# Two-layer network of attention with expert gate, delta-rule attention with feed-forward gate

A Trainium2 kernel in Tile, and a series of changes to it. Each change is traced through the code, then its result is given.

Layer 0 walks 64 steps, eight batches of 512 tokens by eight head pairs, and computes causal attention on the tensor engine, with the projection `s` of batch b handed to `after` at step 8b + 11, or after the loop for batch 7. Before and between the steps `extra` runs the mixture of experts: routing and scatters into the DRAM tile `tab`, experts 0 to 7 at steps 28 to 35, and gathers from `tab2` into `gate` at steps 36 to 43. At step 47 all of `gate` passes through Silu; batches 0 to 4, parked in `x1` until then, are reloaded and released as `xin + s * gate`, while batches 5 to 7 are released directly by `after`. Layer 1 normalizes `x1`, runs delta-rule attention and a feed-forward stack, and `finish` adds their gated product to `x1`. The framework derives waits from the recorded accesses to each tile, in SBUF, PSUM and DRAM alike, and a slot is reused only after every accessor of its former tile.

## The inputs

The reference program's inputs, by name, type and shape:

~~~text
L0_attn_x: float32 [8, 512, 128]
L0_attn_Wq: float32 [128, 128]
L0_attn_Wk: float32 [128, 128]
L0_attn_Wv: float32 [128, 1024]
L0_attn_Wo: float32 [1024, 128]
L0_ffn_w_gate: float32 [128, 8]
L0_ffn_c_fc: float32 [8, 128, 384]
L0_ffn_c_proj: float32 [8, 192, 128]
L1_attn_Wq: float32 [128, 128]
L1_attn_Wk: float32 [128, 128]
L1_attn_Wv: float32 [128, 128]
L1_attn_Wb: float32 [4, 128]
L1_attn_Wdec: float32 [4, 128]
L1_attn_Wmix: float32 [4, 128]
L1_attn_mix_bias: float32 [4]
L1_attn_wq_conv: float32 [128, 4]
L1_attn_wk_conv: float32 [128, 4]
L1_attn_wv_conv: float32 [128, 4]
L1_attn_onorm_w: float32 [32]
L1_attn_Wo: float32 [128, 128]
L1_ffn_wqkv: float32 [2, 128, 1536]
L1_ffn_q_scale: float32 [2, 64]
L1_ffn_k_scale: float32 [2, 64]
L1_ffn_wo: float32 [2, 512, 128]
L1_ffn_ln_g: float32 [2, 128]
L1_ffn_ln_b: float32 [2, 128]
L1_ffn_w1: float32 [2, 128, 682]
L1_ffn_b1: float32 [2, 682]
L1_ffn_w2: float32 [2, 341, 128]
L1_ffn_b2: float32 [2, 128]
~~~

## The kernel

This version passes the check below. Parts that the changes do not touch are left out, as marked.

~~~python
from contextlib import ExitStack
import numpy as np
import concourse.bass as bass
import concourse.tile as tile
from concourse import mybir
from concourse.masks import make_identity
F32 = mybir.dt.float32
F32R = mybir.dt.float32r
BF16 = mybir.dt.bfloat16
I32 = mybir.dt.int32
AF = mybir.ActivationFunctionType
ALU = mybir.AluOpType
AX = mybir.AxisListType
PSUM = bass.MemoryType.PSUM
DRAM = bass.MemoryType.DRAM
P = 128
B, T, D = 8, 512, 128
N = B * T
NT = N // P
TPB = T // P
NEG = -1.0e30
def bc(ap, axis, n):
    u = ap.unsqueeze(axis)
    shape = list(u.shape)
    shape[axis] = n
    return u.to_broadcast(shape)
def strided(ap, dims):
    return bass.AP(tensor=ap.tensor, offset=ap.offset, ap=[list(ap.ap[0])] + [list(d) for d in dims])
def token_rows(ap, b):
    return ap[b * T : (b + 1) * T, :].rearrange("(t p) d -> p t d", p=P)
class Consts:
    def __init__(self, nc, pool):
        self.ident = pool.tile([P, P], F32, name="ident")
        make_identity(nc, self.ident)
        self.ones = pool.tile([P, P], F32, name="ones")
        nc.vector.memset(self.ones, 1.0)
def rsqrt(nc, pool, v, tag):
    r = pool.tile(list(v.shape), F32, name=f"rsq_{tag}", tag=f"rsq{len(v.shape)}")
    h = pool.tile(list(v.shape), F32, name=f"rsh_{tag}", tag=f"rsh{len(v.shape)}")
    nc.scalar.activation(r, v, AF.Sqrt)
    nc.vector.reciprocal(r, r)
    nc.vector.tensor_tensor(h, r, r, ALU.mult)
    nc.vector.tensor_tensor(h, h, v, ALU.mult)
    nc.vector.tensor_scalar(h, h, -0.5, 1.5, ALU.mult, ALU.add)
    nc.vector.tensor_tensor(v, r, h, ALU.mult)
def layernorm_tokens(nc, pool, src, dst, tiles, tag):
    n = len(tiles)
    t0 = tiles[0]
    st = pool.tile([P, n, nc.vector.BN_STATS_DIM], F32, name=f"lnst_{tag}", tag="lnst")
    mv = pool.tile([P, n, 2], F32, name=f"lnmv_{tag}", tag="lnmv")
    for k, t in enumerate(tiles):
        nc.vector.bn_stats(st[:, k, :], src[:, t, :])
        nc.vector.bn_aggr(mv[:, k, :], st[:, k, :])
    rs = pool.tile([P, n], F32, name=f"lnrs_{tag}", tag="lnrs")
    nc.vector.tensor_scalar(rs, mv[:, :, 1], 1e-5, None, ALU.add)
    rsqrt(nc, pool, rs, tag)
    for k, t in enumerate(tiles):
        nc.vector.tensor_scalar(dst[:, t, :], src[:, t, :], mv[:, k, 0:1], rs[:, k : k + 1], ALU.subtract, ALU.mult)
def moe_route(nc, pool, psum, cst, xn, xnT, w_gate, tab):
    E, CAP = 8, 512
    wg = pool.tile([P, E], F32, name="wg")
    nc.sync.dma_start(out=wg, in_=w_gate)
    lg_ps = psum.tile([P, NT, E], F32, name="lg_ps", tag="w")
    for t in range(NT):
        nc.tensor.matmul(lg_ps[:, t, :], lhsT=xnT[:, t * P : (t + 1) * P], rhs=wg, start=True, stop=True)
    lg = pool.tile([P, NT, E], F32, name="lg")
    nc.vector.tensor_copy(lg, lg_ps)
    mx = pool.tile([P, NT], F32, name="r_mx")
    nc.vector.tensor_reduce(mx, lg, AX.X, ALU.max)
    p = pool.tile([P, NT, E], F32, name="r_p")
    nc.vector.tensor_tensor(p, lg, bc(mx, 2, E), ALU.subtract)
    nc.scalar.activation(p, p, AF.Exp)
    sm = pool.tile([P, NT], F32, name="r_sm")
# ... lines 74 to 76 left out
    rank = pool.tile([P, NT, E], F32, name="r_rank")
    nc.vector.memset(rank, 0.0)
    tmp = pool.tile([P, NT, E], F32, name="r_tmp")
# ... lines 80 to 94 left out
    msk = pool.tile([P, NT, E], F32, name="r_msk")
    nc.vector.tensor_scalar(msk, rank, 2.0, None, ALU.is_lt)
    before = pool.tile([P, P], F32, name="before")
# ... lines 98 to 102 left out
    both = psum.tile([P, 2, NT, E], F32, name="pre_ps", tag="w")
# ... lines 104 to 106 left out
    cnt = pool.tile([P, NT, E], F32, name="r_cnt")
    nc.vector.tensor_copy(cnt, cnt_ps)
    inc = pool.tile([P, NT, E], F32, name="r_inc")
    for e in range(E):
        nc.vector.tensor_tensor_scan(inc[:, :, e], cst.ones[:, 0:NT], cnt[:, :, e], 0.0, ALU.mult, ALU.add)
    pos = pool.tile([P, NT, E], F32, name="r_pos")
# ... lines 113 to 117 left out
    base_i = pool.tile([P, E], I32, name="r_basei")
    nc.gpsimd.iota(base_i, [[CAP, E]], base=0, channel_multiplier=0)
    base = pool.tile([P, E], F32, name="r_base")
# ... lines 121 to 123 left out
    for k in range(2):
        nc.vector.tensor_scalar(msk, rank, float(k), None, ALU.is_equal)
        wk = pool.tile([P, NT], F32, name=f"r_w{k}")
        sl = pool.tile([P, NT], F32, name=f"r_slot{k}")
        vl = pool.tile([P, NT], F32, name=f"r_vl{k}")
# ... lines 129 to 131 left out
        off = pool.tile([P, NT], F32, name=f"r_off{k}")
        nc.vector.tensor_scalar(off, vl, -65536.0, 65536.0, ALU.mult, ALU.add)
        nc.vector.tensor_tensor(off, off, sl, ALU.add)
        si = pool.tile([P, NT], I32, name=f"r_si{k}")
        nc.vector.tensor_copy(si, off)
        nc.vector.tensor_tensor(sl, sl, vl, ALU.mult)
        gi = pool.tile([P, NT], I32, name=f"r_gi{k}")
# ... lines 139 to 141 left out
        for t in range(NT):
            nc.gpsimd.indirect_dma_start(
                out=tab[:],
                out_offset=bass.IndirectOffsetOnAxis(ap=si[:, t : t + 1], axis=0),
                in_=xn[:, t, :],
                in_offset=None,
                bounds_check=E * CAP - 1,
# ... lines 149 to 151 left out
def moe_experts(nc, pool, psum, cst, tab, tab2, c_fc, c_proj, experts):
    for e in experts:
        cfc = pool.tile([P, 384], F32, name=f"cfc{e}", tag="cfc")
        nc.sync.dma_start(out=cfc, in_=c_fc[e])
        cp0 = pool.tile([P, P], F32, name=f"cp0_{e}", tag="cp0")
        nc.sync.dma_start(out=cp0, in_=c_proj[e, 0:P, :])
        cp1 = pool.tile([64, P], F32, name=f"cp1_{e}", tag="cp1")
        nc.sync.dma_start(out=cp1, in_=c_proj[e, P:192, :])
        rows = slice(e * 512, (e + 1) * 512)
        xe = pool.tile([P, 4, P], F32, name=f"xe{e}", tag="xe")
        nc.gpsimd.dma_start(out=xe, in_=tab[rows, :].rearrange("(t p) d -> p t d", p=P))
        tp = psum.tile([P, 4, P], F32, name=f"xe_ps{e}", tag="w")
        for t in range(4):
            nc.tensor.transpose(tp[:, t, :], xe[:, t, :], cst.ident)
        xeT = pool.tile([P, 512], F32, name=f"xeT{e}", tag="xeT")
        nc.scalar.copy(xeT, tp.rearrange("p t d -> p (t d)"))
        ms = []
        for c0, n in ((0, P), (P, 64)):
            aps = psum.tile([P, 512], F32, name=f"ea{e}_{c0}", tag="w")
            nc.tensor.matmul(aps[:n], lhsT=cfc[:, c0 : c0 + n], rhs=xeT, start=True, stop=True)
            sa = pool.tile([P, 512], F32, name=f"esa{e}_{c0}", tag="esa")
            nc.scalar.activation(sa[:n], aps[:n], AF.Silu)
            gps = psum.tile([P, 512], F32, name=f"eg{e}_{c0}", tag="w")
            nc.tensor.matmul(gps[:n], lhsT=cfc[:, 192 + c0 : 192 + c0 + n], rhs=xeT, start=True, stop=True)
            m = pool.tile([P, 512], F32, name=f"em{e}_{c0}", tag=f"em{c0}")
            nc.vector.tensor_tensor(m[:n], gps[:n], sa[:n], ALU.mult)
            ms.append(m)
        ops = psum.tile([P, 4, P], F32, name=f"eo{e}", tag="w")
# ... lines 180 to 183 left out
        oe = pool.tile([P, 4, P], F32, name=f"oe{e}", tag="xe")
        nc.vector.tensor_copy(oe, ops)
        nc.gpsimd.dma_start(out=tab2[rows, :].rearrange("(t p) d -> p t d", p=P), in_=oe)
def moe_combine(nc, pool, tab2, wts, gidx, gate, groups):
    for q in groups:
        for t in range(4 * q, 4 * q + 4):
            gs = []
            for k in range(2):
                g = pool.tile([P, P], F32, name=f"g{k}_{t}", tag=f"g{k}")
                nc.gpsimd.indirect_dma_start(
                    out=g,
                    out_offset=None,
                    in_=tab2[:],
                    in_offset=bass.IndirectOffsetOnAxis(ap=gidx[k][:, t : t + 1], axis=0),
                )
                gs.append(g)
            nc.vector.tensor_scalar(gate[:, t, :], gs[0], wts[0][:, t : t + 1], None, ALU.mult)
            nc.vector.scalar_tensor_tensor(
                gate[:, t, :], gs[1], wts[1][:, t : t + 1], gate[:, t, :], ALU.mult, ALU.add
            )
class Attn0:
    def __init__(self, nc, ctx, tc, cst, wpool, dram, zeros, ones, Wq, Wk, Wv, Wo):
        self.nc, self.cst = nc, cst
        self.wqk = wpool.tile([P, 2, P], F32, name="wqk0")
        nc.sync.dma_start(out=self.wqk[:, 0, :], in_=Wq)
        nc.sync.dma_start(out=self.wqk[:, 1, :], in_=Wk)
        self.wv = wpool.tile([P, 1024], F32, name="wv0")
        self.wo = wpool.tile([P, 8, P], F32, name="wo0")
        nc.scalar.dma_start(out=self.wv, in_=Wv)
        for e in range(2):
            for G in range(2):
                nc.scalar.dma_start(
                    out=self.wo[64 * e : 64 * e + 64, 4 * G : 4 * G + 4, :],
                    in_=Wo.rearrange("(G e i d) n -> G e d i n", G=2, e=2, i=4)[G, e],
                )
        self.mask = wpool.tile([P, 512], BF16, name="mask0")
        nc.gpsimd.memset(self.mask, 0.0)
        nc.gpsimd.affine_select(
            out=self.mask[:, 384:512],
            in_=self.mask[:, 384:512],
            compare_op=ALU.is_ge,
            fill=NEG,
            base=0,
            pattern=[[-1, P]],
            channel_multiplier=1,
        )
        maskT = wpool.tile([P, P], F32, name="maskT0")
        nc.gpsimd.memset(maskT, 0.0)
        nc.gpsimd.affine_select(
            out=maskT,
            in_=maskT,
            compare_op=ALU.is_ge,
            fill=NEG,
            base=0,
            pattern=[[1, P]],
            channel_multiplier=-1,
        )
        self.maskT = wpool.tile([P, P], BF16, name="maskT0b")
        nc.vector.tensor_copy(self.maskT, maskT)
        self.identb = wpool.tile([P, P], BF16, name="ident0b")
        nc.vector.tensor_copy(self.identb, cst.ident)
        self.qk_d, self.m_d = [], []
        for n in range(2):
            m_d = dram.tile([2, 8, T], F32, name=f"m_d{n}")
            self.m_d.append(m_d)
            self.qk_d.append([])
            for m in range(2):
                d = dram.tile([P, 4, T], F32, name=f"qk_d{n}_{m}")
                nc.sync.dma_start(out=d[:, 3, :], in_=(zeros, ones)[m])
                self.qk_d[n].append(d)
        self.r_d = [dram.tile([2, 4 * T], F32, name=f"r_d{n}") for n in range(4)]
        self.vp = ctx.enter_context(tc.tile_pool(name="a0v", bufs=2))
        self.qk = ctx.enter_context(tc.tile_pool(name="a0qk", bufs=2))
        self.sk = ctx.enter_context(tc.tile_pool(name="a0sk", bufs=2))
        self.pt = ctx.enter_context(tc.tile_pool(name="a0pt", bufs=2))
        self.cx = ctx.enter_context(tc.tile_pool(name="a0cx", bufs=1))
        self.sm = ctx.enter_context(tc.tile_pool(name="a0sm", bufs=4))
        self.psm = ctx.enter_context(tc.tile_pool(name="a0psm", bufs=2, space=PSUM))
        self.pss = ctx.enter_context(tc.tile_pool(name="a0pss", bufs=3, space=PSUM))
        self.psc = ctx.enter_context(tc.tile_pool(name="a0psc", bufs=2, space=PSUM))
    def values(self, psum, xnT, b, hf):
        nc = self.nc
        vb = self.vp.tile([P, 4, 8, 65], F32, name=f"vb{b}_{hf}", tag="vb")
        nc.vector.memset(vb[:, :, :, 64:65], 1.0)
        for t in range(4):
            ps = psum.tile([P, 512], F32, name=f"v_ps{b}_{t}_{hf}", tag="w")
            nc.tensor.matmul(
                ps,
                lhsT=xnT[:, b * T + t * P : b * T + (t + 1) * P],
                rhs=self.wv[:, hf * 512 : (hf + 1) * 512],
                start=True,
                stop=True,
            )
            nc.scalar.copy(vb[:, t, :, 0:64], ps.rearrange("p (h d) -> p h d", d=64))
        return vb
    def stack(self, psum, xnT, b):
        nc = self.nc
        self.st = []
        for m in range(2):
            hl = self.qk.tile([P, 2, T], F32R, name=f"hl{b}_{m}", tag="hl")
            ps = psum.tile([P, T], F32, name=f"qk_ps{b}_{m}", tag="w")
# ... lines 285 to 291 left out
            s = self.sk.tile([P, 4, T], F32R, name=f"{'QK'[m]}S{b}", tag="QK"[m])
# ... lines 293 to 297 left out
    def maxima(self, b, g, st, mxs):
        nc = self.nc
        q, k = st
        for qb in range(4):
            w = (qb + 1) * P
            for i in range(4):
                rows = slice(32 * i, 32 * i + 32)
                s = self.psm.tile([P, 512], F32, name=f"s{b}_{g}_{qb}_{i}", tag="m")
                nc.tensor.matmul(
                    s[:, 0:w], lhsT=q[rows, g, qb * P : (qb + 1) * P], rhs=k[rows, g, 0:w], start=True, stop=True
                )
                jk = self.sm.tile([P, 512], BF16, name=f"jk{b}_{g}_{qb}_{i}", tag="jk", bufs=2)
# ... lines 310 to 320 left out
    def place_maxima(self, psum, b, hf, st, mxs):
        nc, cst = self.nc, self.cst
        ps = psum.tile([8, T], F32, name=f"m_ps{b}_{hf}", tag="w")
        for qb in range(4):
            nc.tensor.transpose(ps[:, qb * P : (qb + 1) * P], mxs[:, qb, :], cst.ident)
        mh = self.qk.tile([8, 2, T], F32R, name=f"mh{b}_{hf}", tag="hl")
# ... lines 327 to 335 left out
    PTC = (0, 512, 1024, 896)
    @staticmethod
    def head(hp, e):
        return 8 * (hp // 4) + hp % 4 + 4 * e
    def probs(self, b, hp, st):
        nc = self.nc
        q, k = st
        pt = self.pt.tile([P, 2, 1280], F32, name=f"pt{b}_{hp}", tag="pt")
        sc = float(8.0**-0.5)
        def block(s, c0, e, j):
            h = self.head(hp, e)
            g, i = h // 4, h % 4
            rows = slice(32 * i, 32 * i + 32)
            w = 512 - j * P
            nc.tensor.matmul(
                s[:, c0 : c0 + w], lhsT=k[rows, g, j * P : (j + 1) * P], rhs=q[rows, g, j * P : T],
                start=True, stop=False,
            )
            nc.tensor.matmul(s[:, c0 : c0 + P], lhsT=self.identb, rhs=self.maskT, start=False, stop=True)
        for e in range(2):
            for n, js in enumerate(((0,), (1, 3))):
                s = self.pss.tile([P, 512], F32, name=f"st{b}_{hp}_{e}_{n}", tag="s")
# ... lines 358 to 360 left out
        s = self.pss.tile([P, 2, 256], F32, name=f"st{b}_{hp}_2", tag="s")
# ... lines 362 to 365 left out
    def weigh(self, b, hp, pt, vb, U):
        nc = self.nc
        for e in range(2):
            h = self.head(hp, e)
            c = self.psc.tile([65, T], F32, name=f"c{b}_{h}", tag="c")
# ... lines 371 to 380 left out
    def normalize(self, b, quad, U):
# ... lines 382 to 384 left out
        rc = self.sm.tile([P, 16], F32, name=f"rc{b}_{quad}", tag="rc")
# ... lines 386 to 388 left out
        R = self.cx.tile([64, 4, T], F32, name=f"R{b}_{quad}", tag="R")
        nc.sync.dma_start(out=R, in_=d[1:2, :].rearrange("o (e t) -> o e t", e=4).to_broadcast([64, 4, T]))
        ctxT = self.cx.tile([P, 2, T], F32, name=f"ctxT{b}_{quad}", tag="ctxT", bufs=4)
# ... lines 392 to 397 left out
    def project(self, psum, b, ctx):
        nc = self.nc
        sps = self.psc.tile([P, 4, P], F32, name=f"so_ps{b}", tag="c")
# ... lines 401 to 409 left out
        s = self.cx.tile([P, 4, P], F32, name=f"s0_{b}", tag="s0", bufs=2)
        nc.vector.tensor_copy(s, sps)
        return s
    def run(self, psum, xnT, after, extra):
        steps = [(b, hp) for b in range(B) for hp in range(8)]
        sts, mx, vbs = {}, {}, {}
        def stack(b):
            sts[b] = self.stack(psum, xnT, b)
        def maxima(b, g):
            hf = g // 2
            if g % 2 == 0:
                mx[hf] = self.sm.tile([P, 4, 8], F32, name=f"mxs{b}_{hf}", tag="mxs", bufs=2)
            self.maxima(b, g, sts[b], mx[hf])
            if g % 2 == 1:
                self.place_maxima(psum, b, hf, sts[b], mx[hf])
        def values(b, hf):
            vbs[b, hf] = self.values(psum, xnT, b, hf)
        stack(0)
        for g in range(2):
            maxima(0, g)
        values(0, 0)
        ctx = []
        pt = self.probs(0, 0, sts[0])
        for g in range(2, 4):
            maxima(0, g)
        extra(-1)
        for n, (b, hp) in enumerate(steps):
            cur = pt
            if n + 1 < len(steps):
                b1, hp1 = steps[n + 1]
                pt = self.probs(b1, hp1, sts[b1])
            if hp == 1:
                values(b, 1)
            if hp == 0 and b > 0:
                maxima(b, 3)
            if b + 1 < B:
                if hp == 0:
                    stack(b + 1)
                if hp in (2, 4, 6):
                    maxima(b + 1, hp // 2 - 1)
                if hp == 5:
                    values(b + 1, 0)
            if hp % 2 == 0:
                U = self.cx.tile([65, 4, T], F32, name=f"U{b}_{hp}", tag="U", bufs=3)
            self.weigh(b, hp, cur, vbs[b, hp // 4], U)
            if hp % 2 == 1:
                ctx.append(self.normalize(b, hp // 2, U))
            if hp == 7:
                old, ctx = ctx, []
            extra(n)
            if hp == 3 and b > 0:
                after(b - 1, self.project(psum, b - 1, old))
        after(B - 1, self.project(psum, B - 1, old))
def layer0(nc, tc, cst, a, xin, x1, dram):
    with ExitStack() as ctx:
        big = ctx.enter_context(tc.tile_pool(name="l0big", bufs=1))
        psum = ctx.enter_context(tc.tile_pool(name="l0ps", bufs=1, space=PSUM))
        wp = ctx.enter_context(tc.tile_pool(name="l0w", bufs=1))
        rp = ctx.enter_context(tc.tile_pool(name="l0r", bufs=1))
        lp = ctx.enter_context(tc.tile_pool(name="l0ln", bufs=1))
        ep = ctx.enter_context(tc.tile_pool(name="l0e", bufs=1))
        gp = ctx.enter_context(tc.tile_pool(name="l0g", bufs=2))
        xn = big.tile([P, NT, D], F32, name="xn0")
        xnT = big.tile([P, N], F32, name="xnT0")
        zero = ep.tile([P, 4, P], F32, name="zero", tag="xe")
        nc.vector.memset(zero, 0.0)
        ones = ep.tile([P, T], F32, name="one", tag="xeT")
        nc.vector.memset(ones, 1.0)
        tab = dram.tile([4096, D], F32, name="tab")
        tab2 = dram.tile([4096, D], F32, name="tab2")
        for k in range(8):
            nc.gpsimd.dma_start(
                out=tab[k * 512 : (k + 1) * 512, :].rearrange("(p t) d -> p t d", p=P), in_=zero
            )
        for q in range(8):
            nc.sync.dma_start(out=xn[:, 4 * q : 4 * q + 4, :], in_=token_rows(xin, q))
# ... lines 486 to 489 left out
        def normalized(q0, q1):
            ts = list(range(4 * q0, 4 * q1))
            layernorm_tokens(nc, lp, xn, xn, ts, f"a{q0}")
            for q in range(q0, q1):
                ps = psum.tile([P, 4, P], F32, name=f"xnT_ps{q}", tag="w")
                for k in range(4):
                    nc.tensor.transpose(ps[:, k, :], xn[:, 4 * q + k, :], cst.ident)
                nc.scalar.copy(xnT[:, q * 512 : (q + 1) * 512], ps.rearrange("p k d -> p (k d)"))
        normalized(0, 1)
        gate = xn
        moe = {}
        def extra(n):
            if n == -1:
                normalized(1, 8)
                moe["r"] = moe_route(nc, rp, psum, cst, xn, xnT, a["L0_ffn_w_gate"], tab)
            elif 28 <= n < 36:
                moe_experts(nc, ep, psum, cst, tab, tab2, a["L0_ffn_c_fc"], a["L0_ffn_c_proj"], [n - 28])
            elif 36 <= n < 44:
                b = n - 36
                moe_combine(nc, gp, tab2, *moe["r"], gate, [b])
            elif n == 47:
                for k in range(4):
                    g = gate[:, 8 * k : 8 * k + 8, :]
                    nc.scalar.activation(g, g, AF.Silu)
                for b in range(5):
                    s = at.cx.tile([P, 4, P], F32, name=f"s0_{b}r", tag="s0", bufs=2)
                    nc.gpsimd.dma_start(out=s, in_=token_rows(x1, b))
                    release(b, s)
        def release(b, s):
            xr = gp.tile([P, 4, D], F32, name=f"xr{b}", tag="xr")
            nc.gpsimd.dma_start(out=xr, in_=token_rows(xin, b))
            nc.gpsimd.tensor_tensor(s, s, gate[:, 4 * b : 4 * b + 4, :], ALU.mult)
            nc.gpsimd.tensor_tensor(xr, xr, s, ALU.add)
            nc.gpsimd.dma_start(out=token_rows(x1, b), in_=xr)
        def after(b, s):
            if b < 5:
                nc.sync.dma_start(out=token_rows(x1, b), in_=s)
            else:
                release(b, s)
        at.run(psum, xnT, after, extra)
class Delta:
    def __init__(self, nc, wp, psum, cst, a):
        self.nc, self.cst = nc, cst
        self.w = wp.tile([P, 4, 392], F32, name="d_w")
        small = wp.tile([8, P], F32, name="d_small")
        nc.sync.dma_start(out=small[0:4, :], in_=a["L1_attn_Wb"])
        nc.sync.dma_start(out=small[4:8, :], in_=a["L1_attn_Wmix"])
        ps = psum.tile([P, 4, P], F32, name="dw_ps", tag="w")
        nc.tensor.transpose(ps[:, 0, 0:8], small, cst.ident[0:8, 0:8])
        nc.vector.tensor_copy(self.w[:, 3, 384:392], ps[:, 0, 0:8])
        wdec = wp.tile([4, P], F32, name="d_wdec")
        nc.sync.dma_start(out=wdec, in_=a["L1_attn_Wdec"])
        ps = psum.tile([P, 4, P], F32, name="dd_ps", tag="w")
        nc.tensor.transpose(ps[:, 0, 0:4], wdec, cst.ident[0:4, 0:4])
        self.wdec = wp.tile([P, 4, 32], F32, name="d_wdecT")
        nc.vector.tensor_copy(self.wdec, bc(ps[:, 0, 0:4], 2, 32))
        self.mixb = wp.tile([1, 4], F32, name="d_mixb")
        nc.sync.dma_start(out=self.mixb, in_=a["L1_attn_mix_bias"])
        for k, nm in enumerate("qkv"):
            nat = wp.tile([P, P], F32, name=f"d_nat{nm}", tag="d_nat", bufs=2)
            nc.sync.dma_start(out=nat, in_=a[f"L1_attn_W{nm}"])
            cw = wp.tile([P, 4], F32, name=f"d_cw{nm}", tag="d_cw", bufs=2)
            nc.sync.dma_start(out=cw, in_=a[f"L1_attn_w{nm}_conv"])
            ps = psum.tile([P, 4, P], F32, name=f"dw_ps{nm}", tag="w")
            for j in range(4):
                sc = wp.tile([P, P], F32, name=f"d_sc{nm}{j}", tag="d_sc", bufs=2)
                nc.vector.tensor_scalar(sc, nat, cw[:, j : j + 1], None, ALU.mult)
                nc.tensor.transpose(ps[:, j, :], sc, cst.ident)
            nc.vector.tensor_copy(self.w[:, :, k * P : (k + 1) * P], ps)
        nat = wp.tile([P, P], F32, name="d_nato", tag="d_nat", bufs=2)
        nc.sync.dma_start(out=nat, in_=a["L1_attn_Wo"])
        on = wp.tile([P, 1], F32, name="d_on")
        for h in range(4):
            nc.sync.dma_start(out=on[32 * h : 32 * h + 32, :], in_=a["L1_attn_onorm_w"])
        ps = psum.tile([P, 4, P], F32, name="dwo_ps", tag="w")
        nc.tensor.transpose(ps[:, 0, :], nat, cst.ident)
        self.wo = wp.tile([P, P], F32, name="d_wo")
        nc.vector.tensor_scalar(self.wo, ps[:, 0, :], on, None, ALU.mult)
        self.strict = wp.tile([P, 32], F32, name="d_strict")
        self.incl = wp.tile([P, 32], F32, name="d_incl")
        self.block = wp.tile([P, P], F32, name="d_block")
        nc.gpsimd.memset(self.strict, -1.0)
        nc.gpsimd.memset(self.incl, 1.0)
        nc.gpsimd.memset(self.block, 0.0)
        for c in range(4):
            q = slice(32 * c, 32 * c + 32)
            nc.gpsimd.affine_select(
                out=self.strict[q, :], in_=self.strict[q, :], compare_op=ALU.is_gt, fill=0.0, base=0,
                pattern=[[-1, 32]], channel_multiplier=1,
            )
            nc.gpsimd.affine_select(
                out=self.incl[q, :], in_=self.incl[q, :], compare_op=ALU.is_ge, fill=0.0, base=0,
                pattern=[[1, 32]], channel_multiplier=-1,
            )
            nc.gpsimd.memset(self.block[q, q], 1.0)
        self.zero = wp.tile([1, 512], F32, name="d_zero")
        nc.vector.memset(self.zero, 0.0)
    def group(self, tc, xp, g, s1T):
        nc, cst = self.nc, self.cst
        with ExitStack() as ctx:
            gp = ctx.enter_context(tc.tile_pool(name=f"dg{g}", bufs=1))
            self.gp = gp
            with ExitStack() as c1:
                self._prepare(tc, c1, xp, g)
            with ExitStack() as c2:
                self._scan(tc, c2, g, s1T)
    def _prepare(self, tc, ctx, xp, g):
        nc, cst, gp = self.nc, self.cst, self.gp
        sp = ctx.enter_context(tc.tile_pool(name=f"ds{g}", bufs=2))
        psum = ctx.enter_context(tc.tile_pool(name=f"dp{g}", bufs=3, space=PSUM))
        psa = ctx.enter_context(tc.tile_pool(name=f"dpa{g}", bufs=4, space=PSUM))
        qkv = gp.tile([P, 16, 384], F32, name=f"d_qkv{g}")
        bm = gp.tile([P, 16, 8], F32, name=f"d_bm{g}")
        ema = gp.tile([P, 4, 4, P], F32, name=f"d_ema{g}")
        vb = gp.tile([P, 4, 4, P], F32, name=f"d_vb{g}")
        qT = gp.tile([P, 4, T], F32, name=f"d_qT{g}")
        kT = gp.tile([P, 4, T], F32, name=f"d_kT{g}")
        kbT = gp.tile([P, 4, T], F32, name=f"d_kbT{g}")
        A2T = gp.tile([P, 64, 32], F32, name=f"d_A2T{g}")
        ss = sp.tile([P, 16, 8], F32, name=f"d_ss{g}", bufs=1)
        for bl in range(4):
            b = 4 * g + bl
            for t in range(4):
                bt = 4 * bl + t
                pr = psum.tile([P, 392], F32, name=f"d_pr{b}_{t}", tag="w")
# ... lines 615 to 624 left out
                sg = sp.tile([P, 384], F32, name=f"d_sg{b}_{t}", tag="sg")
# ... lines 626 to 629 left out
            sq = sp.tile([P, 4, 256], F32, name=f"d_sq{b}", tag="sq")
# ... lines 631 to 634 left out
            gps = psum.tile([P, T], F32, name=f"d_gps{b}", tag="w")
# ... lines 636 to 638 left out
            gam = sp.tile([P, T], F32, name=f"d_gam{b}", tag="gam")
            nc.scalar.activation(gam, gps, AF.Sigmoid)
            vps = psum.tile([P, T], F32, name=f"d_vps{b}", tag="w")
            for t in range(4):
                nc.tensor.transpose(vps[:, t * P : (t + 1) * P], qkv[:, 4 * bl + t, 256:384], cst.ident)
            vg = sp.tile([P, T], F32, name=f"d_vg{b}", tag="vg")
            nc.vector.scalar_tensor_tensor(vg, gam, 1.0, vps, ALU.subtract, ALU.mult)
            em = sp.tile([P, T], F32, name=f"d_em{b}", tag="em")
            nc.vector.tensor_tensor_scan(em, gam, vg, 0.0, ALU.mult, ALU.subtract)
            eps = psum.tile([P, 4, P], F32, name=f"d_eps{b}", tag="w")
# ... lines 649 to 659 left out
        for bl in range(4):
# ... lines 661 to 664 left out
            kb = sp.tile([P, 4, P], F32, name=f"d_kb{b}", tag="kb")
# ... lines 666 to 671 left out
            for dst, src in ((qT, qkv[:, four, 0:P]), (kT, qkv[:, four, P:256]), (kbT, kb)):
                ps = psum.tile([P, 4, P], F32, name=f"d_tps{b}", tag="w")
# ... lines 674 to 676 left out
        A = gp.tile([P, 64, 32], F32, name=f"d_A{g}", tag="TT")
        for dst, lt, rt, mask in ((A, kbT, kT, self.strict), (A2T, kT, qT, self.incl)):
            banks = [psa.tile([P, 16, 32], F32, name=f"d_aps{g}_{h}", tag="a") for h in range(4)]
# ... lines 680 to 694 left out
        Ap = sp.tile([P, 2, 32, 32], F32, name=f"d_Ap{g}", bufs=1)
        Tp = sp.tile([P, 2, 32, 32], F32, name=f"d_Tp{g}", bufs=1)
# ... lines 697 to 701 left out
        for i in range(1, 32):
            for s in range(2):
                pr = sp.tile([P, 1024], F32, name=f"d_fs{g}_{i}_{s}", tag="sq")
# ... lines 705 to 709 left out
        TT = gp.tile([P, 64, 32], F32, name=f"d_TT{g}", tag="TT")
# ... lines 711 to 714 left out
    def _scan(self, tc, ctx, g, s1T):
        nc, cst, gp = self.nc, self.cst, self.gp
        qkv, bm, ema, vb, qT, kbT, TT, A2T = self.t
        k_tok = qkv[:, :, P:256].rearrange("p (b t) d -> p b t d", b=4)
        mix = bm.rearrange("p (b t) e -> p b t e", b=4)
        TTv = TT.rearrange("p (h b t) i -> p h b t i", h=4, b=4)
        A2v = A2T.rearrange("p (h b t) i -> p h b t i", h=4, b=4)
        sp = ctx.enter_context(tc.tile_pool(name=f"dz{g}", bufs=2))
        ps1 = ctx.enter_context(tc.tile_pool(name=f"dz1{g}", bufs=1, space=PSUM))
        ps2 = ctx.enter_context(tc.tile_pool(name=f"dz2{g}", bufs=2, space=PSUM))
        S_ps = ps1.tile([P, 4, P], F32, name=f"d_S{g}")
# ... lines 726 to 733 left out
        S = sp.tile([P, 4, P], F32, name=f"d_Sb{g}", tag="S")
        nc.vector.memset(S, 0.0)
        o_all = sp.tile([P, 4, 4, P], F32, name=f"d_o{g}", bufs=1)
        ms = sp.tile([P, 4, 16], F32, name=f"d_ms{g}", bufs=1)
        for t in range(4):
            O = ps2.tile([P, 4, P], F32, name=f"d_O{g}_{t}", tag="O")
            for c in range(4):
                r = slice(32 * c, 32 * c + 32)
                cols = slice(t * P + 32 * c, t * P + 32 * c + 32)
                R_ps = ps2.tile([P, 4, P], F32, name=f"d_R{g}_{t}_{c}", tag="R")
                for b in range(4):
                    nc.tensor.matmul(R_ps[r, b, :], lhsT=kbT[:, b, cols], rhs=S[:, b, :], start=True, stop=True)
                R = sp.tile([P, 4, P], F32, name=f"d_Rs{g}_{t}_{c}", tag="Rs")
                nc.vector.tensor_tensor(R[r], vb[r, :, t, :], R_ps[r], ALU.subtract)
                U_ps = ps1.tile([P, 4, P], F32, name=f"d_U{g}_{t}_{c}", tag="U")
                for b in range(4):
# ... lines 750 to 754 left out
                U = sp.tile([P, 4, P], F32, name=f"d_Us{g}_{t}_{c}", tag="Us")
# ... lines 756 to 772 left out
                S = sp.tile([P, 4, P], F32, name=f"d_Sb{g}_{t}_{c}", tag="S")
                nc.vector.tensor_tensor(S, S_ps, bc(self.block, 1, 4), ALU.mult)
            dl = sp.tile([P, 4, P], F32, name=f"d_dl{g}_{t}", tag="dl")
# ... lines 776 to 779 left out
            sq = sp.tile([P, 4, P], F32, name=f"d_osq{g}_{t}", tag="osq")
# ... lines 781 to 788 left out
        for b in range(4):
            ps = ps2.tile([P, T], F32, name=f"d_oT{g}_{b}", tag="R")
            for t in range(4):
                nc.tensor.transpose(ps[:, t * P : (t + 1) * P], o_all[:, t, b, :], cst.ident)
            oT = sp.tile([P, T], F32, name=f"d_oTs{g}_{b}", tag="oT")
            nc.scalar.copy(oT, ps)
            wps = ps2.tile([P, T], F32, name=f"d_wo{g}_{b}", tag="O")
            nc.tensor.matmul(wps, lhsT=self.wo, rhs=oT, start=True, stop=True)
            nc.vector.tensor_copy(s1T[:, 4 * g + b, :], wps)
def transpose_normalized(nc, tc, cst, x1, xp):
    with ExitStack() as ctx:
        lp = ctx.enter_context(tc.tile_pool(name="t1", bufs=2))
        psum = ctx.enter_context(tc.tile_pool(name="t1ps", bufs=4, space=PSUM))
        nc.gpsimd.memset(xp[:, :, 0:3], 0.0)
        for b in range(B):
            x = lp.tile([P, 4, D], F32, name=f"x1_{b}", tag="x1")
            nc.sync.dma_start(out=x, in_=token_rows(x1, b))
            xn = lp.tile([P, 4, D], F32, name=f"xn1_{b}", tag="xn")
            layernorm_tokens(nc, lp, x, xn, list(range(4)), f"b{b}")
            ps = psum.tile([P, 4, P], F32, name=f"xp_ps{b}", tag="w")
            for t in range(4):
                nc.tensor.transpose(ps[:, t, :], xn[:, t, :], cst.ident)
            nc.scalar.copy(xp[:, b, 3 : 3 + T], ps.rearrange("p t d -> p (t d)"))
def layer1_attention(nc, tc, cst, a, xp, s1T):
    with ExitStack() as ctx:
        wp = ctx.enter_context(tc.tile_pool(name="dw", bufs=1))
        with tc.tile_pool(name="dwps", bufs=4, space=PSUM) as psum:
            dl = Delta(nc, wp, psum, cst, a)
        for g in range(2):
            dl.group(tc, xp, g, s1T)
HID = 341
HCH = ((0, P), (P, P), (2 * P, HID - 2 * P))
def rotary_tables():
    half = np.arange(0, 64, 2, dtype=np.float32)
    inv = np.float32(1.0) / np.float32(10000.0) ** (half / np.float32(64))
    t = np.arange(T, dtype=np.float32)
    fr = t[:, None] * inv[None, :]
    fr = np.concatenate([fr, fr], axis=-1).astype(np.float64)
    scale = ((half.astype(np.float64) + 25.6) / 89.6)[None, :] ** ((t - T // 2) / 32.0)[:, None].astype(np.float64)
    scale = np.concatenate([scale, scale], axis=-1)
    cos = np.cos(fr)
    sin = np.sin(fr)
    sin[:, :32] *= -1.0
    return np.stack([cos * scale, sin * scale, cos / scale, sin / scale]).astype(np.float32)
class Ffn:
    def __init__(self, nc, ctx, tc, cst, a):
        self.nc, self.cst, self.a = nc, cst, a
        self.cp = ctx.enter_context(tc.tile_pool(name="fc", bufs=1))
        self.wp = ctx.enter_context(tc.tile_pool(name="fw", bufs=1))
        self.bp = ctx.enter_context(tc.tile_pool(name="fb", bufs=2))
        self.sp = ctx.enter_context(tc.tile_pool(name="fs", bufs=2))
        self.tp = ctx.enter_context(tc.tile_pool(name="ft", bufs=4))
        self.psum = ctx.enter_context(tc.tile_pool(name="fps", bufs=2, space=PSUM))
        self.pss = ctx.enter_context(tc.tile_pool(name="fpss", bufs=3, space=PSUM))
        self.psp = ctx.enter_context(tc.tile_pool(name="fpsp", bufs=2, space=PSUM))
        self.pso = ctx.enter_context(tc.tile_pool(name="fpso", bufs=1, space=PSUM))
        self.rot = self.cp.tile([P, 4, 4, 64], F32, name="f_rot")
        nc.sync.dma_start(out=self.rot, in_=a["rotary"].rearrange("k (t p) d -> p k t d", p=P))
        self.band = self.cp.tile([P, 192], F32, name="f_band")
        nc.gpsimd.memset(self.band, 0.0)
        nc.gpsimd.affine_select(
            out=self.band, in_=self.band, compare_op=ALU.is_ge, fill=NEG, base=0, pattern=[[1, 192]],
            channel_multiplier=-1,
        )
        nc.gpsimd.affine_select(
            out=self.band, in_=self.band, compare_op=ALU.is_ge, fill=NEG, base=64, pattern=[[-1, 192]],
            channel_multiplier=1,
        )
        self.mean = self.cp.tile([P, P], F32, name="f_mean")
        nc.vector.memset(self.mean, 1.0 / D)
    def weights(self, l):
        nc, a, wp, cst = self.nc, self.a, self.wp, self.cst
        self.wqkv = wp.tile([P, 1536], F32, name=f"f_wqkv{l}", tag="wqkv")
        nc.sync.dma_start(out=self.wqkv, in_=a["L1_ffn_wqkv"][l])
        self.wo = wp.tile([P, 4, P], F32, name=f"f_wo{l}", tag="wo")
        nc.scalar.dma_start(out=self.wo, in_=a["L1_ffn_wo"][l].rearrange("(c p) d -> p c d", p=P))
        self.w1 = wp.tile([P, 2 * HID], F32, name=f"f_w1{l}", tag="w1")
        nc.sync.dma_start(out=self.w1, in_=a["L1_ffn_w1"][l])
        self.w2 = wp.tile([P, 3, P], F32, name=f"f_w2{l}", tag="w2")
        self.b1 = wp.tile([P, 6], F32, name=f"f_b1{l}", tag="b1")
# ... lines 869 to 875 left out
        cols = wp.tile([P, 3], F32, name=f"f_cols{l}", tag="cols")
# ... lines 877 to 879 left out
        for hf in range(2):
            for k, (c0, n) in enumerate(HCH):
                c1 = hf * HID + c0
                col = slice(3 * hf + k, 3 * hf + k + 1)
                ps = self.psum.tile([P, 1], F32, name=f"f_b1ps{l}_{hf}_{k}", tag="w")
                nc.tensor.matmul(ps[0:n, :], lhsT=self.w1[:, c1 : c1 + n], rhs=lb, start=True, stop=True)
                nc.vector.tensor_tensor(self.b1[0:n, col], self.b1[0:n, col], ps[0:n, :], ALU.add)
        qk = wp.tile([1, P], F32, name=f"f_qk{l}", tag="qk")
        nc.sync.dma_start(out=qk[:, 0:64], in_=a["L1_ffn_q_scale"][l])
        nc.sync.dma_start(out=qk[:, 64:128], in_=a["L1_ffn_k_scale"][l])
        ps = self.psum.tile([P, P], F32, name=f"f_qkps{l}", tag="w")
        nc.tensor.matmul(ps, lhsT=cst.ones[0:1, :], rhs=qk, start=True, stop=True)
        self.tab = wp.tile([P, 4, 4, 64], F32, name=f"f_tab{l}", tag="tab")
# ... lines 893 to 903 left out
    def add_residual(self, y, b, ps, bias=None):
        nc = self.nc
        for rows, c in ((slice(0, 64), 0), (slice(64, 128), 1)):
            d = y[rows, b, c : c + T]
            if bias is None:
                nc.vector.tensor_tensor(d, ps[rows, :], d, ALU.add)
            else:
                nc.vector.scalar_tensor_tensor(d, ps[rows, :], bias[rows, :], d, ALU.add, ALU.add)
# ... lines 912 to 923 left out
    def _project(self, y, l, b):
        nc, cst = self.nc, self.cst
        u = f"{l}_{b}"
        q = self.bp.tile([P, 4, 512], F32, name=f"f_q{u}", tag="q")
        k = self.bp.tile([P, 4, 512], F32, name=f"f_k{u}", tag="k")
        v = self.bp.tile([P, 4, 512], F32, name=f"f_v{u}", tag="v")
        ss = self.bp.tile([P, 2, 4, 8], F32, name=f"f_ss{u}", tag="ss")
        for t in range(4):
            h = y[:, b, t * P : (t + 1) * P]
            for m, dst in enumerate((q, k)):
                ps = self.psum.tile([P, 512], F32, name=f"f_p{u}_{t}_{m}", tag="w")
                nc.tensor.matmul(ps, lhsT=h, rhs=self.wqkv[:, 512 * m : 512 * m + 512], start=True, stop=True)
                sq = self.sp.tile([P, 512], F32, name=f"f_sq{u}_{t}_{m}", tag="sq")
# ... lines 937 to 939 left out
                rc = self.sp.tile([P, 8, 64], F32, name=f"f_rc{u}_{t}_{m}", tag="rc")
                rs = self.sp.tile([P, 8, 64], F32, name=f"f_rs{u}_{t}_{m}", tag="rs")
# ... lines 942 to 951 left out
            ps = self.psum.tile([P, 512], F32, name=f"f_pv{u}_{t}", tag="w")
# ... lines 953 to 956 left out
        rq = self.bp.tile([P, 4, 8], F32, name=f"f_rq{u}", tag="rq")
        nc.vector.tensor_scalar(rq, ss[:, 0], 8.0, None, ALU.mult)
        qT = self.bp.tile([P, 4, T], F32, name=f"f_qT{u}", tag="qT")
        kT = self.bp.tile([P, 4, T], F32, name=f"f_kT{u}", tag="kT")
        for t in range(4):
            k4 = k[:, t, :].rearrange("p (h d) -> p h d", d=64)
            nc.gpsimd.tensor_tensor(k4, k4, bc(ss[:, 1, t, :], 2, 64), ALU.mult)
            for src, dst in ((q, qT), (k, kT)):
                ps = self.psum.tile([P, 4, P], F32, name=f"f_tp{u}_{t}", tag="w")
# ... lines 966 to 969 left out
    def _scores(self, l, b, t):
# ... lines 971 to 975 left out
        mx = self.tp.tile([P, 8], F32, name=f"f_mx{u}_{t}", tag="mx")
        sm = self.tp.tile([P, 8], F32, name=f"f_sm{u}_{t}", tag="sm")
        pr = self.sp.tile([P, 8, 192], F32, name=f"f_pr{u}_{t}", tag="pr")
        for pp in range(2):
            for s in range(2):
                sps = self.pss.tile([P, 2, 192], F32, name=f"f_s{u}_{t}_{pp}_{s}", tag="s")
# ... lines 982 to 1003 left out
        nb = self.tp.tile([P, 8], F32, name=f"f_nb{u}_{t}", tag="nb")
# ... lines 1005 to 1015 left out
    def _values(self, y, l, b, t, scored):
# ... lines 1017 to 1020 left out
        if t == 0:
            self.oT = self.bp.tile([P, 4, T], F32, name=f"f_oT{u}", tag="oT", bufs=1)
        oT = self.oT
        nc.vector.reciprocal(sm, sm)
        ops = self.pso.tile([P, 8, 64], F32, name=f"f_o{u}_{t}", tag="o")
        for hf in range(2):
            own = self.psp.tile([P, 4, P], F32, name=f"f_own{u}_{t}_{hf}", tag="p")
            for i in range(4):
                nc.tensor.transpose(own[:, i, :], pr[:, 4 * hf + i, 64:192], cst.ident)
            pt = self.sp.tile([P, 4, P], F32, name=f"f_pt{u}_{t}_{hf}", tag="pt")
            nc.vector.tensor_copy(pt, own)
            if t > 0:
                prev = self.psp.tile([P, 4, P], F32, name=f"f_prev{u}_{t}_{hf}", tag="p")
                for i in range(4):
                    nc.tensor.transpose(prev[0:64, i, :], pr[:, 4 * hf + i, 0:64], cst.ident)
                pv = self.sp.tile([P, 4, P], F32, name=f"f_pp{u}_{t}_{hf}", tag="pp")
# ... lines 1037 to 1045 left out
        o = self.sp.tile([P, 8, 64], F32, name=f"f_os{u}_{t}", tag="os")
        nc.vector.tensor_tensor(o, ops, bc(sm, 2, 64), ALU.mult)
        ps = self.psum.tile([P, 4, P], F32, name=f"f_otp{u}_{t}", tag="w")
# ... lines 1049 to 1052 left out
        if t == 3:
            ps = self.psum.tile([P, T], F32, name=f"f_wops{u}", tag="w")
# ... lines 1055 to 1057 left out
    def feed_forward(self, y, l):
        nc, cst = self.nc, self.cst
        vps = self.pso.tile([P, NT], F32, name=f"f_var{l}", tag="o")
        halves = [self.bp.tile([P, 4, T], F32, name=f"f_hc{l}_{k}", tag="q") for k in range(2)]
        hcs = [halves[b // 4][:, b % 4, :] for b in range(B)]
        for b in range(B):
            h = y[:, b, 0:T]
            mps = self.psum.tile([P, T], F32, name=f"f_mps{l}_{b}", tag="w")
            nc.tensor.matmul(mps, lhsT=self.mean, rhs=h, start=True, stop=True)
            nc.vector.tensor_tensor(hcs[b], h, mps, ALU.subtract)
            sq = self.sp.tile([P, T], F32, name=f"f_hsq{l}_{b}", tag="sq")
# ... lines 1069 to 1074 left out
        rs = self.tp.tile([P, NT], F32, name=f"f_rstd{l}", tag="rstd", bufs=1)
        nc.vector.tensor_scalar(rs, vps, 1e-5, None, ALU.add)
        rsqrt(nc, self.tp, rs, f"fv{l}")
        for b in range(B):
            rps = self.psum.tile([P, T], F32, name=f"f_rps{l}_{b}", tag="w")
# ... lines 1080 to 1088 left out
            hn = self.sp.tile([P, T], F32, name=f"f_hn{l}_{b}", tag="os")
            nc.vector.scalar_tensor_tensor(hn, hcs[b], self.lg, rps, ALU.mult, ALU.mult)
            ms = []
            for k, (c0, n) in enumerate(HCH):
                gps = self.pss.tile([P, T], F32, name=f"f_g{l}_{b}_{k}", tag="s")
                nc.tensor.matmul(gps[0:n], lhsT=self.w1[:, HID + c0 : HID + c0 + n], rhs=hn, start=True, stop=True)
                gl = self.sp.tile([P, T], F32, name=f"f_gl{l}_{b}_{k}", tag="pp")
                nc.scalar.activation(gl[0:n], gps[0:n], AF.Gelu, bias=self.b1[0:n, 3 + k : 4 + k])
                aps = self.psp.tile([P, T], F32, name=f"f_a{l}_{b}_{k}", tag="p")
                nc.tensor.matmul(aps[0:n], lhsT=self.w1[:, c0 : c0 + n], rhs=hn, start=True, stop=True)
                m = self.sp.tile([P, T], F32, name=f"f_m{l}_{b}_{k}", tag=("rc", "rs", "pt")[k])
# ... lines 1100 to 1103 left out
            ps = self.psum.tile([P, T], F32, name=f"f_w2ps{l}_{b}", tag="w")
# ... lines 1105 to 1107 left out
def skew(nc, xp, y):
    nc.gpsimd.memset(y[64:128, :, 0:1], 0.0)
    nc.gpsimd.memset(y[0:64, :, T : T + 1], 0.0)
    for b in range(B):
        nc.vector.tensor_copy(y[0:64, b, 0:T], xp[0:64, b, 3 : 3 + T])
        nc.scalar.copy(y[64:128, b, 1 : T + 1], xp[64:128, b, 3 : 3 + T])
def layer1_ffn(nc, tc, cst, a, y):
    with ExitStack() as ctx:
        f = Ffn(nc, ctx, tc, cst, a)
        for l in range(2):
            f.weights(l)
            f.attention(y, l)
            f.feed_forward(y, l)
def finish(nc, tc, cst, x1, y, s1T, out):
    with ExitStack() as ctx:
        pool = ctx.enter_context(tc.tile_pool(name="fin", bufs=3))
        psum = ctx.enter_context(tc.tile_pool(name="finps", bufs=4, space=PSUM))
        for b in range(B):
            g = pool.tile([P, T + 1], F32, name=f"fin_g{b}", tag="g")
            nc.scalar.activation(g, y[:, b, :], AF.Silu)
            for rows, c in ((slice(0, 64), 0), (slice(64, 128), 1)):
                nc.vector.tensor_tensor(s1T[rows, b, :], s1T[rows, b, :], g[rows, c : c + T], ALU.mult)
            ps = psum.tile([P, 4, P], F32, name=f"fin_ps{b}", tag="w")
            for t in range(4):
                nc.tensor.transpose(ps[:, t, :], s1T[:, b, t * P : (t + 1) * P], cst.ident)
            o = pool.tile([P, 4, P], F32, name=f"fin_o{b}", tag="o")
            nc.sync.dma_start(out=o, in_=token_rows(x1, b))
            nc.vector.tensor_tensor(o, o, ps, ALU.add)
            nc.sync.dma_start(out=token_rows(out, b), in_=o)
def network(tc, out, a):
    nc = tc.nc
    with ExitStack() as ctx:
        cp = ctx.enter_context(tc.tile_pool(name="const", bufs=1))
        dram = ctx.enter_context(tc.tile_pool(name="dram", bufs=1, space=DRAM))
        xin = a["L0_attn_x"].rearrange("b t d -> (b t) d")
        x1 = dram.tile([N, D], F32, name="x1")
        cst = Consts(nc, cp)
        layer0(nc, tc, cst, a, xin, x1, dram)
        yp = ctx.enter_context(tc.tile_pool(name="resid", bufs=1))
        y = yp.tile([P, B, T + 1], F32, name="y")
        s1T = yp.tile([P, B, T], F32, name="s1T")
        with tc.tile_pool(name="xp", bufs=1) as xpp:
            xp = xpp.tile([P, B, T + 3], F32, name="xp")
            transpose_normalized(nc, tc, cst, x1, xp)
            skew(nc, xp, y)
            layer1_attention(nc, tc, cst, a, xp, s1T)
        layer1_ffn(nc, tc, cst, a, y)
        finish(nc, tc, cst, x1, y, s1T, out.rearrange("b t d -> (b t) d"))
_INS = [
    "L0_attn_x",
# ... lines 1158 to 1187 left out
_COLUMNS = {
# ... lines 1189 to 1197 left out
def kernel(**inputs):
# ... lines 1199 to 1207 left out
    for name, v in data.items():
        arrays[f"in_{name}_dram"] = v
        aps[name] = nc.dram_tensor(f"in_{name}_dram", v.shape, mybir.dt.from_np(v.dtype), kind="ExternalInput").ap()
    out = nc.dram_tensor("out_0_dram", (B, T, D), F32, kind="ExternalOutput").ap()
# ... lines 1212 to 1216 left out
~~~

## The check

Each version is built for the chip and then run in the instruction-level simulator with its race detector on. The run must end, and the outputs must be finite and agree with the reference within bounds. A version can fail by a data race (a PSUM bank conflict among them), a semaphore race, a deadlock, NaN or inf, wrong values, a read of memory that it has not written, or a refusal by the build. The simulator fills memory that was never written with NaN and refuses most reads of bytes that still belong to an earlier tile. Tile gives a tile its slot at its first write; tiles of one tag take their slots in the order in which the code first writes them, while other ready work may be reordered; a deadlock over slots is found when the kernel is built.

## Change 1, to the kernel above

~~~diff
--- before.py
+++ after.py
@@ -201,6 +201,8 @@
             nc.vector.scalar_tensor_tensor(
                 gate[:, t, :], gs[1], wts[1][:, t : t + 1], gate[:, t, :], ALU.mult, ALU.add
             )
+        g4 = gate[:, 4 * q : 4 * q + 4, :]
+        nc.scalar.activation(g4, g4, AF.Silu)
 class Attn0:
     def __init__(self, nc, ctx, tc, cst, wpool, dram, zeros, ones, Wq, Wk, Wv, Wo):
         self.nc, self.cst = nc, cst
@@ -507,11 +509,7 @@
             elif 36 <= n < 44:
                 b = n - 36
                 moe_combine(nc, gp, tab2, *moe["r"], gate, [b])
-            elif n == 47:
-                for k in range(4):
-                    g = gate[:, 8 * k : 8 * k + 8, :]
-                    nc.scalar.activation(g, g, AF.Silu)
-                for b in range(5):
+                if b < 4:
                     s = at.cx.tile([P, 4, P], F32, name=f"s0_{b}r", tag="s0", bufs=2)
                     nc.gpsimd.dma_start(out=s, in_=token_rows(x1, b))
                     release(b, s)
@@ -522,8 +520,8 @@
             nc.gpsimd.tensor_tensor(xr, xr, s, ALU.add)
             nc.gpsimd.dma_start(out=token_rows(x1, b), in_=xr)
         def after(b, s):
-            if b < 5:
-                nc.sync.dma_start(out=token_rows(x1, b), in_=s)
+            if b < 4:
+                nc.gpsimd.dma_start(out=token_rows(x1, b), in_=s)
             else:
                 release(b, s)
         at.run(psum, xnT, after, extra)
~~~

The change moves the Silu into `moe_combine`, reloads and releases batches 0 to 3 right after their combine, and has `after` release batch 4 directly and park batches 0 to 3 through gpsimd. Two things are to be checked: whether the parked rows of `x1` are written before each reload into `s`, and whether `gate` for batch 4 is combined and activated before `after` calls `release`.

`run` calls `after(b - 1, ...)` at hp 3 of batch b, which is step 8b + 3. Batches 0 to 3 are therefore parked at steps 11, 19, 27 and 35, and reloaded at steps 36 to 39. `x1` is a DRAM tile, and `token_rows(x1, b)` names the same 512 rows in the store and in the load, so the load carries a wait on the store's completion. Each new `s` takes one of the two "s0" slots only after every accessor of the slot's former tile, a parked `s` or an earlier reload. The store in `release` depends through `xr` and `s` on the reload, so it cannot overtake it.

`moe_combine` handles group 4 at step 40 and ends with `nc.scalar.activation(g4, g4, AF.Silu)`. `after` receives batch 4 at step 43, and its multiply on gpsimd waits for that activation. Groups 5 to 7 are activated at steps 41 to 43 and released at steps 51, 59 and after the loop. The whole-`gate` Silu is removed by the diff, so each tile passes through Silu once and each batch is released once.

Verdict: it passes the check.

Result: the version passed the check.

## Change 2, on top of change 1

~~~diff
--- before.py
+++ after.py
@@ -511,7 +511,7 @@
                 moe_combine(nc, gp, tab2, *moe["r"], gate, [b])
                 if b < 4:
                     s = at.cx.tile([P, 4, P], F32, name=f"s0_{b}r", tag="s0", bufs=2)
-                    nc.gpsimd.dma_start(out=s, in_=token_rows(x1, b))
+                    nc.sync.dma_start(out=s, in_=token_rows(x1, b))
                     release(b, s)
         def release(b, s):
             xr = gp.tile([P, 4, D], F32, name=f"xr{b}", tag="xr")
@@ -520,8 +520,8 @@
             nc.gpsimd.tensor_tensor(xr, xr, s, ALU.add)
             nc.gpsimd.dma_start(out=token_rows(x1, b), in_=xr)
         def after(b, s):
-            if b < 4:
-                nc.gpsimd.dma_start(out=token_rows(x1, b), in_=s)
+            if b < 5:
+                nc.sync.dma_start(out=token_rows(x1, b), in_=s)
             else:
                 release(b, s)
         at.run(psum, xnT, after, extra)
~~~

The change moves the parking store and the reload of `s` from gpsimd to sync and raises the bound in `after` from `b < 4` to `b < 5`. Two things are to be checked: whether every batch that `after` parks in `x1` is later reloaded and released, and whether each reload on the sync queue waits for the parking store of the same rows.

`after` is called for batch b at step 8b + 11 for b up to 6: batches 0 to 4 at steps 11, 19, 27, 35 and 43. With `if b < 5:` all five are now parked by `nc.sync.dma_start(out=token_rows(x1, b), in_=s)`. The reload stands under `if b < 4:` in the branch for steps 36 to 43, so only batches 0 to 3 are reloaded and released, at steps 36 to 39. Batch 4 passes that branch at step 40 with b = 4, which the condition excludes, and it is parked three steps later. Nothing in `extra` or `after` takes it up again: rows 2048 to 2559 of `x1` keep the bare projection `s`, with neither the factor `gate` nor the residual `xin`.

The sync queue is no order in itself: the Trainium skill, page "DMA: Bandwidth & Descriptors", says completion is not first-in first-out per issuing engine. The reload and the parking store name the same rows of a tracked DRAM tile, however, so the load waits for the store's completion semaphore. That place holds, and layer 1 and `finish` read an ungated batch 4.

Verdict: it gives wrong values.

Result: the version gave wrong values.

~~~text
output 0 (8, 512, 128): relative error 2.731e-01 (under 2e-2 is asked for); farthest at (4, 36, 68): 218.36358642578125 for 1236.4962158203125
~~~

## Change 3, on top of change 1

~~~diff
--- before.py
+++ after.py
@@ -159,7 +159,7 @@
         nc.sync.dma_start(out=cp1, in_=c_proj[e, P:192, :])
         rows = slice(e * 512, (e + 1) * 512)
         xe = pool.tile([P, 4, P], F32, name=f"xe{e}", tag="xe")
-        nc.gpsimd.dma_start(out=xe, in_=tab[rows, :].rearrange("(t p) d -> p t d", p=P))
+        nc.sync.dma_start(out=xe, in_=tab[rows, :].rearrange("(t p) d -> p t d", p=P))
         tp = psum.tile([P, 4, P], F32, name=f"xe_ps{e}", tag="w")
         for t in range(4):
             nc.tensor.transpose(tp[:, t, :], xe[:, t, :], cst.ident)
@@ -183,7 +183,7 @@
             nc.tensor.matmul(ops[:, t, :], lhsT=ms[1][:64, cols], rhs=cp1, start=False, stop=True)
         oe = pool.tile([P, 4, P], F32, name=f"oe{e}", tag="xe")
         nc.vector.tensor_copy(oe, ops)
-        nc.gpsimd.dma_start(out=tab2[rows, :].rearrange("(t p) d -> p t d", p=P), in_=oe)
+        nc.scalar.dma_start(out=tab2[rows, :].rearrange("(t p) d -> p t d", p=P), in_=oe)
 def moe_combine(nc, pool, tab2, wts, gidx, gate, groups):
     for q in groups:
         for t in range(4 * q, 4 * q + 4):
@@ -511,17 +511,17 @@
                 moe_combine(nc, gp, tab2, *moe["r"], gate, [b])
                 if b < 4:
                     s = at.cx.tile([P, 4, P], F32, name=f"s0_{b}r", tag="s0", bufs=2)
-                    nc.gpsimd.dma_start(out=s, in_=token_rows(x1, b))
+                    nc.sync.dma_start(out=s, in_=token_rows(x1, b))
                     release(b, s)
         def release(b, s):
             xr = gp.tile([P, 4, D], F32, name=f"xr{b}", tag="xr")
-            nc.gpsimd.dma_start(out=xr, in_=token_rows(xin, b))
+            nc.sync.dma_start(out=xr, in_=token_rows(xin, b))
             nc.gpsimd.tensor_tensor(s, s, gate[:, 4 * b : 4 * b + 4, :], ALU.mult)
             nc.gpsimd.tensor_tensor(xr, xr, s, ALU.add)
-            nc.gpsimd.dma_start(out=token_rows(x1, b), in_=xr)
+            nc.sync.dma_start(out=token_rows(x1, b), in_=xr)
         def after(b, s):
             if b < 4:
-                nc.gpsimd.dma_start(out=token_rows(x1, b), in_=s)
+                nc.sync.dma_start(out=token_rows(x1, b), in_=s)
             else:
                 release(b, s)
         at.run(psum, xnT, after, extra)
~~~

The change moves the plain transfers of `moe_experts`, the reload, `release` and `after` from the gpsimd queue to sync, with the `tab2` store on scalar. Two things are to be checked: whether the gpsimd gathers from `tab2` wait for every expert's store, and whether each sync load of `tab` or `x1` waits for all earlier writes of the rows it reads.

Expert e stores rows 512e to 512e + 511 of `tab2` at step 28 + e, now from the scalar queue. The gathers start at step 36 and pass `in_=tab2[:]`, all 4096 rows, so each overlaps all eight stores and gpsimd waits for their completion. The Trainium skill, page "DMA: Bandwidth & Descriptors", makes the full semaphore increment the proof that data has landed; the wait is on it, whichever queue issued the store.

The `xe` load on sync reads rows of `tab` written by the zero fill of the same block and by scatters with `out=tab[:]`, all traced by step -1, and the overlap makes it wait for them. Batches 0 to 3 are parked at steps 11 to 35 and reloaded at 36 to 39 from the same rows of `x1`; `transpose_normalized` loads rows that `release` stored. Each is a read after a write on one DRAM tile.

Tag "xe" has one slot: the next `xe` load waits for the scalar store of `oe`, which waits for the vector copy of `ops`. These waits all point to earlier code, so no circle forms.

Verdict: it passes the check.

Result: the version passed the check.

## Change 4, to the kernel above

~~~diff
--- before.py
+++ after.py
@@ -522,8 +522,8 @@
             nc.gpsimd.tensor_tensor(xr, xr, s, ALU.add)
             nc.gpsimd.dma_start(out=token_rows(x1, b), in_=xr)
         def after(b, s):
-            if b < 5:
-                nc.sync.dma_start(out=token_rows(x1, b), in_=s)
+            if b < 4:
+                nc.gpsimd.dma_start(out=token_rows(x1, b), in_=s)
             else:
                 release(b, s)
         at.run(psum, xnT, after, extra)
~~~

The change lowers the bound in `after` from 5 to 4, so that batch 4 goes straight to `release`, and issues the remaining parking stores from gpsimd. Two things are to be checked: whether `gate` for batch 4 has passed through Silu when `after` calls `release`, and whether the `x1` rows of every batch reloaded at step 47 hold the bare projection `s`.

`moe_combine` leaves `gate` as the weighted sum v; the Silu is applied at step 47 by `nc.scalar.activation(g, g, AF.Silu)`. Group 4 is combined at step 40. `run` hands batch 4 to `after` at step 8 * 5 + 3 = 43, and with `if b < 4:` it goes to `release` there. The multiply by `gate[:, 4 * b : 4 * b + 4, :]` is traced before the Silu, which must wait for it as a later write, so it reads v without Silu. The store puts `xin + s * v` in rows 2048 to 2559 of `x1`.

Batches 0 to 3 are parked at steps 11, 19, 27 and 35 from gpsimd, and their reloads wait for those stores, so their rows hold the bare `s`. The loop at step 47 is still `for b in range(5):` and also reloads batch 4. That load waits for the store of the first `release` and receives `xin + s * v`. The second `release` then writes `xin + (xin + s * v) * Silu(v)`.

Either fault alone would leave batch 4 wrong: without the second pass its rows would hold `xin + s * v`, and with the Silu in time the second pass would still take a finished row for `s`.

Verdict: it gives wrong values.

Result: the version gave wrong values.

~~~text
output 0 (8, 512, 128): relative error 6.174e-01 (under 2e-2 is asked for); farthest at (4, 74, 10): -8777.7412109375 for -733.4444580078125
~~~

## Change 5, on top of change 3

~~~diff
--- before.py
+++ after.py
@@ -159,7 +159,7 @@
         nc.sync.dma_start(out=cp1, in_=c_proj[e, P:192, :])
         rows = slice(e * 512, (e + 1) * 512)
         xe = pool.tile([P, 4, P], F32, name=f"xe{e}", tag="xe")
-        nc.sync.dma_start(out=xe, in_=tab[rows, :].rearrange("(t p) d -> p t d", p=P))
+        nc.gpsimd.dma_start(out=xe, in_=tab[rows, :].rearrange("(t p) d -> p t d", p=P))
         tp = psum.tile([P, 4, P], F32, name=f"xe_ps{e}", tag="w")
         for t in range(4):
             nc.tensor.transpose(tp[:, t, :], xe[:, t, :], cst.ident)
@@ -183,7 +183,7 @@
             nc.tensor.matmul(ops[:, t, :], lhsT=ms[1][:64, cols], rhs=cp1, start=False, stop=True)
         oe = pool.tile([P, 4, P], F32, name=f"oe{e}", tag="xe")
         nc.vector.tensor_copy(oe, ops)
-        nc.scalar.dma_start(out=tab2[rows, :].rearrange("(t p) d -> p t d", p=P), in_=oe)
+        nc.gpsimd.dma_start(out=tab2[rows, :].rearrange("(t p) d -> p t d", p=P), in_=oe)
 def moe_combine(nc, pool, tab2, wts, gidx, gate, groups):
     for q in groups:
         for t in range(4 * q, 4 * q + 4):
~~~

The change returns the `xe` load from `tab` and the `oe` store to `tab2` in `moe_experts` to the gpsimd queue, leaving the other transfers where they are. Two things are to be checked: whether the gathers in `moe_combine` wait until every expert's `tab2` store has landed, and whether the `xe` load waits for the zero fill and the scatters into `tab`.

The store of `oe` puts rows 512e to 512e + 511 into `tab2` at steps 28 to 35, and the gathers read `in_=tab2[:]` from step 36 on. Both now issue from gpsimd. The Trainium skill, page "DMA: Bandwidth & Descriptors", says one queue does not order a read behind an earlier write; the completion semaphore does. The 4096 rows that each gather names overlap all eight stores, so the framework puts that wait before the gather.

The zero fills write `tab` in eight blocks of 512 rows and the scatters write `out=tab[:]`, both ahead of step 28. The `xe` load of rows `e * 512` to `(e + 1) * 512` overlaps them and waits for their completion.

The gpsimd stream can advance: a store of `oe` waits for the vector copy, that for matmuls, and those for an `xe` load earlier in the same stream. The single "xe" slot passes from `xe` to `oe` and on in code order. The multiply and the add in `release` wait for sync loads, the vector copy of `s` and the Silu of `gate`, and the sync store of `xr` for the gpsimd add, each earlier in the code.

Verdict: it passes the check.

Result: the version passed the check.
